# Cross-attention sync queue: a serialised crossbar-transpose DMA ahead of the first key, value and output-weight loads

A Trainium2 kernel in raw Bass, reviewed for correctness before it was run.

## The reference

~~~python
import numpy as np
import jax
import jax.numpy as jnp
def _softmax(x, axis=-1):
    return jax.nn.softmax(x, axis=axis)
def _gelu(x):
    return jax.nn.gelu(x, approximate=True)
def _silu(x):
    return jax.nn.silu(x)
def _sigmoid(x):
    return jax.nn.sigmoid(x)
def _layernorm(x, axis=-1, eps=1e-05):
    m = jnp.mean(x, axis=axis, keepdims=True)
    v = jnp.var(x, axis=axis, keepdims=True)
    return (x - m) / jnp.sqrt(v + eps)
def _scatter_add(tgt, idx, src, axis=0):
    return tgt.at[idx].add(src)
def _segment_sum(src, seg, n):
    return jax.ops.segment_sum(src, seg, n)
kernel_name = 'mk_decoder_postln_d1_seqx_r8_eb2bc0'
def setup_inputs(seed: int=0):
    np.random.seed(seed)
    _w = jnp.asarray
    def _rec_inputs():
        import jax
        import jax.numpy as jnp
        _rk = jax.random.key(seed)
        x = -0.0005207 + 1.001 * jax.random.normal(jax.random.fold_in(_rk, 1), (2, 256, 512), jnp.float32)
        _lenS = 256 - jax.random.randint(jax.random.fold_in(_rk, 7), (2,), 0, max(1, 256 // 4) + 1, jnp.int32)
        _lenS2 = 512 - jax.random.randint(jax.random.fold_in(_rk, 8), (2,), 0, max(1, 512 // 4) + 1, jnp.int32)
        _ctx_4096P = jax.random.normal(jax.random.fold_in(_rk, 11), (2, 16, 512), jnp.float32)
        _ctx_4096c = jax.random.dirichlet(jax.random.fold_in(_rk, 511), 0.3 * jnp.ones((16,), jnp.float32), (2, 512))
        _ctx_4096t = jnp.einsum('bsk,bkd->bsd', _ctx_4096c, _ctx_4096P)
        _ctx_4096t = _ctx_4096t * jax.lax.rsqrt(jnp.mean(jnp.square(_ctx_4096t)) + 1e-12) * 0.953939
        ctx_4096 = -0.00010331 + 0.999899 * (_ctx_4096t + 0.3 * jax.random.normal(jax.random.fold_in(_rk, 611), (2, 512, 512), jnp.float32))
        return (x, ctx_4096)
    x, ctx_4096 = _rec_inputs()
    def _L0_attn_setup():
        import jax, jax.numpy as jnp
        import numpy as np
        import math
        HIDDEN = 512
        NUM_HEADS = 32
        HEAD_DIM = HIDDEN // NUM_HEADS
        SCALE = 1.0 / HEAD_DIM
        def _alibi_slopes(n_heads: int) -> np.ndarray:
            cp2 = 2 ** math.floor(math.log2(n_heads))
            base = 2 ** (-2 ** (-(math.log2(cp2) - 3)))
            slopes = base ** np.arange(1, cp2 + 1, dtype=np.float32)
            if cp2 != n_heads:
                extra_base = 2 ** (-2 ** (-(math.log2(2 * cp2) - 3)))
                n_rem = min(cp2, n_heads - cp2)
                extra = extra_base ** np.arange(1, 1 + 2 * n_rem, 2, dtype=np.float32)
                slopes = np.concatenate([slopes, extra])
            return slopes.astype(np.float32)
        key = jax.random.key(seed)
        k1, k2, k3, k4, k5 = jax.random.split(key, 5)
        B, S = (2, 256)
        return {'hidden_states': jax.random.normal(k1, (B, S, HIDDEN), dtype=jnp.float32), 'w_attn': jax.random.normal(k2, (HIDDEN, 3 * HIDDEN), dtype=jnp.float32) * 0.02, 'b_attn': jnp.zeros((3 * HIDDEN,), dtype=jnp.float32), 'w_proj': jax.random.normal(k3, (HIDDEN, HIDDEN), dtype=jnp.float32) * 0.02, 'b_proj': jnp.zeros((HIDDEN,), dtype=jnp.float32)}
    _L0_attn_all = _L0_attn_setup()
    _L0_attn_in = {k: v for k, v in _L0_attn_all.items() if k in ('w_attn', 'b_attn', 'w_proj', 'b_proj')}
    del _L0_attn_all
    def _L0_xattn_setup():
        import jax, jax.numpy as jnp
        import numpy as np
        HEADS = 32
        KV_HEADS = 8
        HEAD_DIM = 128
        EPS = 1e-06
        def rms_norm(x, w):
            var = jnp.mean(jnp.square(x.astype(jnp.float32)), axis=-1, keepdims=True)
            return (x.astype(jnp.float32) * jax.lax.rsqrt(var + EPS)).astype(x.dtype) * w
        key = jax.random.key(seed)
        ks = jax.random.split(key, 6)
        bsz, n_lat, seq, hidden = (8, 64, 512, 512)
        return {'latents': jax.random.normal(ks[0], (bsz, n_lat, hidden), jnp.float32), 'context': jax.random.normal(ks[1], (bsz, seq, hidden), jnp.float32), 'Wq': jax.random.normal(ks[2], (hidden, HEADS * HEAD_DIM), jnp.float32) * 0.02, 'Wk': jax.random.normal(ks[3], (hidden, KV_HEADS * HEAD_DIM), jnp.float32) * 0.02, 'Wv': jax.random.normal(ks[4], (hidden, KV_HEADS * HEAD_DIM), jnp.float32) * 0.02, 'Wo': jax.random.normal(ks[5], (HEADS * HEAD_DIM, hidden), jnp.float32) * 0.02, 'q_norm_w': jnp.ones((HEAD_DIM,), jnp.float32), 'k_norm_w': jnp.ones((HEAD_DIM,), jnp.float32)}
    _L0_xattn_all = _L0_xattn_setup()
    _L0_xattn_in = {k: v for k, v in _L0_xattn_all.items() if k in ('Wq', 'Wk', 'Wv', 'Wo', 'q_norm_w', 'k_norm_w')}
    del _L0_xattn_all
    def _L0_ffn_setup():
        import jax, jax.numpy as jnp
        import numpy as np
        B, L, H, Dh, M = (4, 256, 16, 32, 128)
        D = H * Dh
        key = jax.random.key(seed)
        kx, ku, kd, kp = jax.random.split(key, 4)
        x = jax.random.normal(kx, (B, L, D), dtype=jnp.float32)
        up = jax.random.normal(ku, (H, Dh, M), dtype=jnp.float32)
        down = jax.random.normal(kd, (H, M, Dh), dtype=jnp.float32)
        perm = jax.random.permutation(kp, D)
        return {'x': x, 'up': up, 'down': down, 'perm': perm}
    _L0_ffn_all = _L0_ffn_setup()
    _L0_ffn_in = {k: v for k, v in _L0_ffn_all.items() if k in ('up', 'down', 'perm')}
    del _L0_ffn_all
    return {'x': x, 'ctx_4096': ctx_4096, 'L0_attn_w_attn': _L0_attn_in['w_attn'], 'L0_attn_b_attn': _L0_attn_in['b_attn'], 'L0_attn_w_proj': _L0_attn_in['w_proj'], 'L0_attn_b_proj': _L0_attn_in['b_proj'], 'L0_xattn_Wq': _L0_xattn_in['Wq'], 'L0_xattn_Wk': _L0_xattn_in['Wk'], 'L0_xattn_Wv': _L0_xattn_in['Wv'], 'L0_xattn_Wo': _L0_xattn_in['Wo'], 'L0_xattn_q_norm_w': _L0_xattn_in['q_norm_w'], 'L0_xattn_k_norm_w': _L0_xattn_in['k_norm_w'], 'L0_ffn_up': _L0_ffn_in['up'], 'L0_ffn_down': _L0_ffn_in['down'], 'L0_ffn_perm': _L0_ffn_in['perm']}
def reference(x, ctx_4096, L0_attn_w_attn, L0_attn_b_attn, L0_attn_w_proj, L0_attn_b_proj, L0_xattn_Wq, L0_xattn_Wk, L0_xattn_Wv, L0_xattn_Wo, L0_xattn_q_norm_w, L0_xattn_k_norm_w, L0_ffn_up, L0_ffn_down, L0_ffn_perm):
    import jax
    import jax.numpy as jnp
    def _L0_attn_ref(hidden_states, w_attn, b_attn, w_proj, b_proj):
        import jax, jax.numpy as jnp
        import numpy as np
        import math
        HIDDEN = 512
        NUM_HEADS = 32
        HEAD_DIM = HIDDEN // NUM_HEADS
        SCALE = 1.0 / HEAD_DIM
        def _alibi_slopes(n_heads: int) -> np.ndarray:
            cp2 = 2 ** math.floor(math.log2(n_heads))
            base = 2 ** (-2 ** (-(math.log2(cp2) - 3)))
            slopes = base ** np.arange(1, cp2 + 1, dtype=np.float32)
            if cp2 != n_heads:
                extra_base = 2 ** (-2 ** (-(math.log2(2 * cp2) - 3)))
                n_rem = min(cp2, n_heads - cp2)
                extra = extra_base ** np.arange(1, 1 + 2 * n_rem, 2, dtype=np.float32)
                slopes = np.concatenate([slopes, extra])
            return slopes.astype(np.float32)
        B, S, _ = hidden_states.shape
        H, D = (NUM_HEADS, HEAD_DIM)
        qkv = hidden_states @ w_attn + b_attn
        q, k, v = jnp.split(qkv, 3, axis=-1)
        q = q.reshape(B, S, H, D)
        k = k.reshape(B, S, H, D)
        v = v.reshape(B, S, H, D)
        scores = jnp.einsum('bqhd,bkhd->bhqk', q, k) * SCALE
        slopes = jnp.asarray(_alibi_slopes(H))
        pos = jnp.arange(S)
        rel = pos[None, :] - pos[:, None]
        bias = slopes[:, None, None] * rel[None, :, :]
        causal = rel <= 0
        scores = jnp.where(causal[None, None], scores + bias[None], -jnp.inf)
        attn = jax.nn.softmax(scores, axis=-1)
        out = jnp.einsum('bhqk,bkhd->bqhd', attn, v).reshape(B, S, HIDDEN)
        return out @ w_proj + b_proj
    def _L0_xattn_ref(latents, context, Wq, Wk, Wv, Wo, q_norm_w, k_norm_w):
        import jax, jax.numpy as jnp
        import numpy as np
        HEADS = 32
        KV_HEADS = 8
        HEAD_DIM = 128
        EPS = 1e-06
        def rms_norm(x, w):
            var = jnp.mean(jnp.square(x.astype(jnp.float32)), axis=-1, keepdims=True)
            return (x.astype(jnp.float32) * jax.lax.rsqrt(var + EPS)).astype(x.dtype) * w
        bsz, q_len, hidden = latents.shape
        kv = jnp.concatenate([context, latents], axis=1)
        kv_len = kv.shape[1]
        groups = HEADS // KV_HEADS
        q = (latents @ Wq).reshape(bsz, q_len, HEADS, HEAD_DIM).transpose(0, 2, 1, 3)
        k = (kv @ Wk).reshape(bsz, kv_len, KV_HEADS, HEAD_DIM).transpose(0, 2, 1, 3)
        v = (kv @ Wv).reshape(bsz, kv_len, KV_HEADS, HEAD_DIM).transpose(0, 2, 1, 3)
        q = rms_norm(q, q_norm_w)
        k = rms_norm(k, k_norm_w)
        qg = q.reshape(bsz, KV_HEADS, groups, q_len, HEAD_DIM)
        scale = 1.0 / np.sqrt(HEAD_DIM)
        scores = jnp.einsum('bhgqd,bhkd->bhgqk', qg, k) * scale
        probs = jax.nn.softmax(scores.astype(jnp.float32), axis=-1).astype(q.dtype)
        out = jnp.einsum('bhgqk,bhkd->bhgqd', probs, v)
        out = out.reshape(bsz, HEADS, q_len, HEAD_DIM).transpose(0, 2, 1, 3)
        out = out.reshape(bsz, q_len, HEADS * HEAD_DIM)
        return out @ Wo
    def _L0_ffn_ref(x, up, down, perm):
        import jax, jax.numpy as jnp
        import numpy as np
        B, L, H, Dh, M = (4, 256, 16, 32, 128)
        D = H * Dh
        b, l, Dm = x.shape
        h, d = (up.shape[0], up.shape[1])
        unperm = jnp.argsort(perm)
        t = x.reshape(b * l, Dm)
        t = t[:, perm]
        t = t.reshape(b * l, h, d)
        t = jnp.einsum('bhd,hdm->bhm', t, up)
        t = jax.nn.gelu(t, approximate=False)
        t = jnp.einsum('bhm,hmd->bhd', t, down)
        t = t.reshape(b * l, h * d)
        t = t[:, unperm]
        out = t.reshape(b, l, Dm)
        return out
    x = _layernorm(x + _L0_attn_ref(x, L0_attn_w_attn, L0_attn_b_attn, L0_attn_w_proj, L0_attn_b_proj), axis=-1)
    x = _layernorm(x + _L0_xattn_ref(x, ctx_4096, L0_xattn_Wq, L0_xattn_Wk, L0_xattn_Wv, L0_xattn_Wo, L0_xattn_q_norm_w, L0_xattn_k_norm_w), axis=-1)
    x = _layernorm(x + _L0_ffn_ref(x, L0_ffn_up, L0_ffn_down, L0_ffn_perm), axis=-1)
    return x
_drawn_inputs = setup_inputs
def setup_inputs(seed=0):
    import zlib
    import numpy as np
    out = dict(_drawn_inputs(seed))
    spreads = {'L0_attn_b_attn': (0.0, 0.1),
     'L0_attn_b_proj': (0.0, 0.1),
     'L0_xattn_q_norm_w': (1.0, 0.6),
     'L0_xattn_k_norm_w': (1.0, 0.6)}
    factors = {}
    for name, (base, spread) in spreads.items():
        noise = np.random.default_rng([zlib.crc32(name.encode()), seed]).standard_normal(out[name].shape)
        drawn = base * np.exp(spread * noise) if base else spread * noise
        out[name] = jnp.asarray(drawn.astype(out[name].dtype))
    for name, factor in factors.items():
        out[name] = (out[name] * factor).astype(out[name].dtype)
    return out
~~~

## The kernel before

This version passed the check below.

Parts that the change does not touch are left out, as marked.

~~~python
from contextlib import ExitStack
import concourse.bass as bass
from concourse import mybir
P = 128
ALU = mybir.AluOpType
ACT = mybir.ActivationFunctionType
AX = mybir.AxisListType
F32 = mybir.dt.float32
F32R = mybir.dt.float32r
I32 = mybir.dt.int32
B, S, D = 2, 256, 512
TOK = B * S
TT = TOK // P
KT = D // P
C = 512
CT = C // P
LN_EPS = 1e-5
SA_HEADS, SA_DIM = 32, 16
SA_SCALE = 1.0 / SA_DIM
SLOPES = [2.0 ** (-(h + 1) / 4) for h in range(SA_HEADS)]
MASKED = -1e36
XH, KVH, HD = 32, 8, 128
GRP = XH // KVH
KEYS = C + S
KTL = KEYS // P
HALF = KEYS // 2
X_SCALE = float(HD) ** -0.5
RMS_EPS = 1e-6
FH, FD, FM = 16, 32, 128
HPT = P // FD
# ... lines 31 to 36 left out
class Tensors:
    def __init__(self, nc, ctx):
        self.nc, self.ctx = nc, ctx
    def sb(self, name, shape, dt=F32):
        return self.ctx.enter_context(self.nc.sbuf_tensor(name, shape, dt))
    def sem(self, name):
        return self.ctx.enter_context(self.nc.semaphore(name))
HB = SA_HEADS * B
PER_TILE = P // SA_DIM
LT = S // P
ROWS = B * (CT + LT)
PARTS = 8
QUAD = 4
UT = 4
QUADS = [(b, m, odd) for b in range(B) for m in range(KT) for odd in range(2)]
NQ = len(QUADS)
# ... lines 53 to 148 left out
def self_attention_and_keys(nc, d, k):
    with ExitStack() as ctx:
# ... lines 151 to 156 left out
        SLOT = (0, 1, 2, 3, 0, 1, 2)
        ON_VECTOR, ON_POOL = (0, 1, 2, 4, 6, 8), (3, 5, 7)
        padded = [v[:].rearrange("p t (g e) -> p t g e", e=2 * SA_DIM) for v in (k.q_sq, k.q)]
        NCOLS = 3 * KT + 2
# ... lines 161 to 213 left out
        ORDER = order_of_work()
        GH = KVH // 2
        RING, GROUPS = (4, 7), (5, 6)
# ... lines 217 to 299 left out
        def _(pool):
            nc.gpsimd.memset(ident[:], 0.0).then_inc(const, 1)
            nc.gpsimd.iota(rel, [[1, S]], base=-P, channel_multiplier=-1,
                           allow_small_or_imprecise_dtypes=True).then_inc(const, 1)
            pool.wait_ge(const, 2)
            nc.gpsimd.affine_select(out=ident[:], in_=ident[:], compare_op=ALU.not_equal, fill=1.0, base=0,
# ... lines 306 to 653 left out
        def _(pe):
# ... lines 655 to 708 left out
            def scores(c):
# ... lines 710 to 716 left out
                for qt in range(LT):
                    for i in range(QUAD):
                        r = slice(32 * i, 32 * (i + 1))
                        last = nc.tensor.matmul(bank[:, i, qt * P:(2 * qt + 1) * P],
                                                qT[r, m, b * S + qt * P:b * S + (qt + 1) * P],
                                                keys[r, m, b * S:b * S + (qt + 1) * P], start=True, stop=True)
                        if qt == LT - 1:
                            last.then_inc(s_ps, 1)
            def transposes(c, i):
                pe.wait_ge(norm_made, 2 * (QUAD * c + i + 1))
                drained("T", (c, i))
                for j in range(3):
                    last = nc.tensor.transpose(bank[:, bank_of("T", (c, i)), tokens(j)], s_sb[:, c % 2, i, tokens(j)], ident[:])
                last.then_inc(pt_ps, 1)
            def weigh_values(n):
                b, m, _ = QUADS[2 * n]
                at = bank_of("PV", n)
                pe.wait_ge(pt_out, 2 * QUAD * (n + 1))
                drained("PV", n)
                for odds in range(2):
                    for kt in range(LT):
                        for i in range(QUAD):
                            last = nc.tensor.matmul(bank[32 * i:32 * (i + 1), at, kt * P:S],
                                                    padded[odds][:, 2 * b + kt, QUAD * m + i, :],
                                                    pT[:, odds, i, 2 * kt * P:(2 + kt) * P],
                                                    start=odds == 0 and kt == 0, stop=odds == 1 and kt == LT - 1)
                last.then_inc(o_ps, 1)
            def context_transposes(n):
                pe.wait_ge(c_in, 16 * (n + 1))
                drained("CT", n)
                for i in range(KT):
                    last = nc.tensor.transpose(bank[:, bank_of("CT", n), tokens(i)], c_raw[:, tokens(i)], ident[:])
                last.then_inc(ct_ps, 1)
            def key_transposes(n, g):
                pe.wait_ge(knrm_made, 2 * n + g + 1)
                drained("KT", (n, g))
                for h in range(GH):
                    last = nc.tensor.transpose(bank[:, bank_of("KT", (n, g)), tokens(h)], k_rows[:, GH * g + h, :], ident[:])
                last.then_inc(kt_ps, 1)
            def part(n, r):
                if n == ROWS:
                    return
                if r % 2 == 0:
                    drained("part", (n, r))
                    if n == 0 and 3 + r // 2 in ON_POOL:
                        pe.wait_ge(late_los, KT * (ON_POOL.index(3 + r // 2) + 1))
                    elif n == 0:
                        pe.wait_ge(w_los, KT * (ON_VECTOR.index(3 + r // 2) + 1))
                if n < B * CT:
                    if r == 0:
                        pe.wait_ge(ct_lo, n + 1)
                    rows_hi, rows_lo = cT_hi[:, n % 2, :, :], cT_lo[:, n % 2, :, :]
                else:
                    if r == 0:
                        pe.wait_ge(x1t_lo, n - B * CT + 1)
                    w = tokens(n - B * CT)
                    rows_hi, rows_lo = xT_hi[:, :, w], xT_lo[:, :, w]
                slot = SLOT[3 + r // 2]
                for i in range(2 * (r % 2), 2 * (r % 2) + 2):
                    last = three_passes(nc, bank[:, bank_of("part", (n, r)), :], rows_hi[:, i, :], rows_lo[:, i, :],
                                        w_hi[:, slot, i, :], w_lo[:, slot, i, :], i == 0, i == KT - 1)
                if r % 2:
                    last.then_inc(g_ps, 1)
            for what, a in ORDER:
                if what == "V":
                    values(a)
                elif what == "S":
                    scores(a)
                elif what == "T":
                    transposes(*a)
                elif what == "PV":
                    weigh_values(a)
                elif what == "CT":
                    context_transposes(a)
                elif what == "KT":
                    key_transposes(*a)
                elif what == "part":
                    part(*a)
                elif what == "Y":
                    j, half = a
                    if half == 0:
                        pe.wait_ge(late_los, 3 * KT)
                        pe.wait_ge(at_lo, KT * (j // LT + 1))
                        drained("Y", a)
                    for i in (2 * half, 2 * half + 1):
                        last = three_passes(nc, bank[:, bank_of("Y", j), :], xT_hi[:, i, tokens(j)], xT_lo[:, i, tokens(j)],
                                            k.wq_hi[:, i, :], k.wq_lo[:, i, :], i == 0, i == KT - 1)
                    if half:
                        last.then_inc(y_ps, 1)
                elif what == "XT":
                    pe.wait_ge(x1_made, a + 1)
                    drained("XT", a)
                    for i in range(KT):
                        last = nc.tensor.transpose(bank[:, bank_of("XT", a), tokens(i)], x[:, a, i * P:(i + 1) * P], ident[:])
                    last.then_inc(x1t_ps, 1)
                elif what == "Q":
                    pe.wait_ge(x1t_lo, a + 1)
                    if a == 0:
                        pe.wait_ge(s_out, QUAD * NQ)
                        pe.wait_ge(w_los, 6 * KT)
                    for i in range(KT):
                        last = three_passes(nc, bank[:, a, :], xT_hi[:, i, tokens(a)], xT_lo[:, i, tokens(a)],
                                            k.wq_hi[:, i, :], k.wq_lo[:, i, :], i == 0, i == KT - 1)
                    last.then_inc(q_ps, 1)
                elif what == "QT":
                    pe.wait_ge(q_rows_out, a + 1)
                    drained("QT", a)
                    for g in range(GRP):
                        last = nc.tensor.transpose(bank[:, bank_of("QT", a), tokens(g)], k.q[:, a, g * HD:(g + 1) * HD], ident[:])
                    last.then_inc(k.ring_full, 1)
                elif what == "XS":
                    g, tt, _ = first_tile(a)
                    if a == 0:
                        pe.wait_ge(k.ring_out, 2)
                        pe.wait_ge(k.k_split, 2)
                        pe.wait_ge(ss_part, 4 * GRP)
                    elif a >= 2:
                        pe.wait_ge(k.exp_made, a - 1)
                    for a_hi, k_part, start, stop in ((k.qT_hi, k.k_hi, True, False), (k.qT_hi, k.k_lo, False, False),
                                                      (k.qT_lo, k.k_hi, False, True)):
                        for p in range(2):
                            last = nc.tensor.matmul(bank[:, 2 * (a % 2) + p, 0:HALF], a_hi[:, g, tokens(tt)],
                                                    k_part[:, 0, half_keys(p)], start=start, stop=stop)
                    last.then_inc(k.s_full, 1)
UNITS = 2 * B
TILES = UNITS * UT
PIECE = 4
RING = 3
FILLERS = ((("W", 2), ("QT", 2), ("QT", 3), ("W", 3)),
           (("Q", 0), None, None, ("Q", 1)),
           (("Q", 2), ("QT", 0), ("QT", 1), ("W", 0)),
           (("Q", 3), None, None, ("W", 1)))
LAST_FILLERS = ((("W", 2), ("QT", 2), ("QT", 3), None),
                (("W", 3), None, None, None),
                (None, None, None, ("W", 0)),
                (None, None, None, ("W", 1)))
class Turn:
    BEFORE = 2
    EACH = UNITS * KTL + 2 * TT + TT
    def __init__(self, i, first=False, more=True, ahead=True):
        self.i, self.first, self.more, self.ahead = i, first, more, ahead
        begin, shift = (self.BEFORE, 0) if first else (self.BEFORE - 2 + self.EACH * i, self.BEFORE - 2)
        shift = self.BEFORE if first else shift
        self.use, self.bank = {}, {}
        n = 0
        for s in range(UNITS):
            for what, a in self.tensor_order(s):
                if what in ("T", "Q", "QT", "W"):
                    self.use[s, what, a] = begin + n
                    self.bank[s, what, a] = 4 + (shift + n) % RING
                    n += 1
        self.end = begin + n
        self.pieces = 2 + 4 * PIECE * i - (0 if more else PIECE)
    def fillers(self, s):
        kept = []
        for f in (FILLERS if self.more else LAST_FILLERS)[s]:
            from_before = s == 0 and f is not None and f[0] == "W"
            of_next = f is not None and (f[0] == "Q" or s == 2 and f[0] == "QT")
            kept.append(None if from_before and self.first or of_next and not self.more else f)
        return kept
    def scored(self, s):
        return self.more or s < UNITS - 1
    def tensor_order(self, s):
        f = self.fillers(s)
        order = [("T", 0), ("S", 0), ("T", 1), f[0], f[1], ("T", 2), ("O", 0), ("S", 1), ("T", 3), ("O", 1),
                 ("S", 2), ("T", 4), ("O", 2), ("S", 3), ("T", 5), ("O", 3), f[2], f[3], ("O", 4), ("O", 5)]
        if not self.scored(s):
            order.append(order.pop(-3))
        return [e for e in order if e is not None and (e[0] != "S" or self.scored(s))]
    def scalar_order(self, s):
        f = self.fillers(s)
        order = [("T", 0), ("T", 1), ("E", 0), f[0], f[1], ("T", 2), ("T", 3), ("E", 1), ("T", 4), ("E", 2),
                 ("T", 5), ("E", 3), f[2], f[3], ("O", 0)]
        return [e for e in order if e is not None and (e[0] != "E" or self.scored(s))]
    def vector_order(self, s):
        f = self.fillers(s)
        order = [("T", 0), ("M", 0), ("T", 1), ("I", 0), f[0], f[1], ("T", 2), ("M", 1), ("T", 3), ("M", 2), ("I", 1),
                 ("T", 4), ("M", 3), ("I", 2), ("T", 5), ("I", 3), f[2], f[3], ("O", 0)]
        if not self.scored(s):
            order.append(order.pop(-2))
        return [e for e in order if e is not None and (e[0] not in "MI" or self.scored(s))]
assert Turn.EACH % RING == 0
def cross_attention(nc, d, k):
    with ExitStack() as ctx:
        t = Tensors(nc, ctx)
        k_raw = (k.k_raw0, t.sb("xk_raw1", [P, KEYS]))
        v_hi = t.sb("xv_hi", [P, B, KEYS], F32R)
        v_lo = t.sb("xv_lo", [P, B, KEYS], F32R)
        wq_raw, wq_hi, wq_lo = k.wq_raw, k.wq_hi, k.wq_lo
        wo_hi = t.sb("wo_hi", [P, GRP, D], F32R)
        wo_lo = t.sb("wo_lo", [P, GRP, D], F32R)
        q, q_sq, q_ss, q_ms, q_inv, q_rms, minus_half = k.q, k.q_sq, k.q_ss, k.q_ms, k.q_inv, k.q_rms, k.minus_half
        pT_hi = t.sb("pT_hi", [P, KTL, UT * P], F32R)
        pT_lo = t.sb("pT_lo", [P, KTL, UT * P], F32R)
        oT_hi = t.sb("oT_hi", [P, GRP, TOK], F32R)
        oT_lo = t.sb("oT_lo", [P, GRP, TOK], F32R)
        wo_raw = t.sb("wo_raw", [P, GRP, D])
        x, bank, ident = k.x, k.bank, k.ident
        qT_hi, qT_lo, k_hi, k_lo, v_raw = k.qT_hi, k.qT_lo, k.k_hi, k.k_lo, k.v_raw
        prob, mx, nm, rsum, rinv = k.prob, k.mx, k.nm, k.rsum, k.rinv
        k_in, v_in = k.k_in, k.v_in
        wq_in, wo_in = t.sem("wq_in"), t.sem("wo_in")
        piece_hi = t.sem("piece_hi")
        k_split, ring_full, ring_out = k.k_split, k.ring_full, k.ring_out
        v_split, wq_split, wo_split = t.sem("xv_split"), k.wq_split, t.sem("wo_split")
        q_out, qt_his = t.sem("xq_out"), k.qt_his
        ss_part, ms_made = t.sem("ss_part"), t.sem("ms_made")
        first_values_hi = t.sem("first_values_hi")
        flag, begun = k.flag, t.sem("begun")
        inv_made, rms_made = t.sem("inv_made"), t.sem("rms_made")
        s_full, mx_made, nm_made = k.s_full, k.mx_made, k.nm_made
        exp_made, rinv_made, prob_made = k.exp_made, k.rinv_made, k.prob_made
        pt_his = t.sem("pt_his")
        o_full, o_his, o_out = t.sem("o_full"), t.sem("o_his"), t.sem("o_out")
        x_stats, x_mv, var_made, rstd_made, x2_made = (t.sem("x_stats"), t.sem("x_mv"), t.sem("x_var"), t.sem("x_rstd"),
                                                       t.sem("x2_made"))
        perm_in, index_made, perm_made, matrix_made = (t.sem("perm_in"), t.sem("index_made"), t.sem("perm_made"),
                                                       t.sem("matrix_made"))
        perm_row_i, perm_row, index_row = wq_raw[:, 0, :].bitcast(I32), wq_raw[:, 1, :], wq_raw[:, 2, :]
        perm_cols_i, perm_cols = wq_raw[:, 3, 0:KT].bitcast(I32), wq_raw[:, 3, KT:2 * KT]
        index_col = wq_raw[:, 3, 2 * KT:3 * KT]
        block = ctx.enter_context(nc.Block())
        def turns(eng, body):
            body(Turn(0, first=True))
            with eng.Fori(1, KVH - 2) as i:
                body(Turn(i))
            body(Turn(KVH - 2, ahead=False))
            body(Turn(KVH - 1, more=False, ahead=False))
        def first_bank(use):
            return 4 + use % RING
        last_use = Turn(KVH - 1, more=False, ahead=False).end
        last_banks = [4 + (last_use + r) % RING for r in range(2)]
        def tile_of(u, j):
            return 2 * (u % 2) + j // 2, 2 * (u // 2) + j % 2
        def column(u, j):
            g, tt = tile_of(u, j)
            return slice(tt * GRP + g, tt * GRP + g + 1)
        def columns(b):
            return slice(2 * b * GRP, 2 * (b + 1) * GRP)
        @block.sync
        def _(sp):
            wq_view = d["Wq"].rearrange("(k p) (h n) -> h p k n", p=P, n=D)
            wo_view = d["Wo"].rearrange("(h g p) n -> h p g n", p=HD, g=GRP)
            def load_keys(b, i):
                sp.dma_start(k_raw[b][:], k.kT_dram[i, :, b * KEYS:(b + 1) * KEYS]).then_inc(k_in[b], 16)
            def load_values(b, i):
                sp.dma_start(v_raw[:, b, :], k.v_dram[i, :, b * KEYS:(b + 1) * KEYS]).then_inc(v_in[b], 16)
            def load_wq(i):
                sp.dma_start(wq_raw[:], wq_view[i, :, :, :]).then_inc(wq_in, 16)
            def load_wo(i):
                sp.dma_start(wo_raw[:], wo_view[i, :, :, :]).then_inc(wo_in, 16)
            sp.wait_ge(k.v_store, 16 * ROWS)
            sp.wait_ge(k.k_store, 16 * ROWS)
            load_keys(1, 0)
            load_values(1, 0)
            load_wo(0)
            sp.wait_ge(k_split, 2)
            load_keys(0, 1)
            sp.wait_ge(v_split, 2)
            load_values(0, 1)
            sp.wait_ge(k_split, 4)
            load_keys(1, 1)
            sp.wait_ge(wq_split, PIECE)
            load_wq(2)
            def this_head(i):
                sp.wait_ge(v_split, PIECE * i + 4)
                load_values(1, i + 1)
                sp.wait_ge(wo_split, PIECE * i + PIECE)
                load_wo(i + 1)
            def next_head(i):
                sp.wait_ge(k_split, PIECE * i + 6)
                load_keys(0, i + 2)
                sp.wait_ge(v_split, PIECE * i + 6)
                load_values(0, i + 2)
                sp.wait_ge(k_split, PIECE * i + 8)
                load_keys(1, i + 2)
            with sp.Fori(0, KVH - 3) as i:
                this_head(i)
                next_head(i)
                sp.wait_ge(wq_split, PIECE * i + 2 * PIECE)
                load_wq(i + 3)
            this_head(KVH - 3)
            next_head(KVH - 3)
            this_head(KVH - 2)
            sp.wait_ge(wq_split, PIECE * (KVH - 1))
            sp.dma_start(perm_row_i, d["perm"].rearrange("(a n) -> a n", a=1).to_broadcast([P, D])).then_inc(perm_in, 16)
            sp.dma_start(perm_cols_i, d["perm"].rearrange("(k p) -> p k", p=P), allow_slow_non_contiguous=True)\
                .then_inc(perm_in, 16)
        @block.gpsimd
        def _(pool):
            awaited = pool.alloc_register("awaited")
            def wait_alone(sem, value):
                if not isinstance(value, int):
                    pool.reg_mov(awaited, value)
                    value = awaited
                pool.wait_ge(begun, 1)
                pool.wait_ge(sem, value)
            def split(hi, lo, raw, count, done):
                nc.gpsimd.tensor_scalar(hi, raw, 1.0, 1.0, ALU.mult, ALU.mult).then_inc(piece_hi, 1)
                pool.wait_ge(piece_hi, count + 1)
                nc.gpsimd.tensor_tensor(lo, raw, f32(hi), ALU.subtract).then_inc(done, 1)
            def keys(b, piece, i, count):
                w = slice(piece * HALF, (piece + 1) * HALF)
                wait_alone(k_in[b], 16 * i + 16)
                split(k_hi[:, b, w], k_lo[:, b, w], k_raw[b][:, w], count, k_split)
            def values(b, piece, i, count):
                w = slice(piece * HALF, (piece + 1) * HALF)
                wait_alone(v_in[b], 16 * i + 16)
                split(v_hi[:, b, w], v_lo[:, b, w], v_raw[:, b, w], count, v_split)
            def query_weights(piece, i, count):
                wait_alone(wq_in, 16 * i - 16)
                split(wq_hi[:, piece, :], wq_lo[:, piece, :], wq_raw[:, piece, :], count, wq_split)
            def output_weights(piece, i, count):
                wait_alone(wo_in, 16 * i + 16)
                split(wo_hi[:, piece, :], wo_lo[:, piece, :], wo_raw[:, piece, :], count, wo_split)
            def inverse_rms(b, i):
                pool.wait_ge(ms_made, 2 * i + b - 1)
                nc.gpsimd.tensor_tensor(q_inv[:, columns(b)], q_ms[:, columns(b)], minus_half[:, columns(b)], ALU.pow)\
                    .then_inc(inv_made, 1)
            def norm(n, s):
                wait_alone(rinv_made, n + 1)
                nc.gpsimd.tensor_scalar(prob[:, s, :], prob[:, s, :], rinv[:, s:s + 1], 1.0, ALU.mult, ALU.mult)\
                    .then_inc(prob_made, 1)
            def body(turn):
                i, c = turn.i, turn.pieces
                def norms(s, tiles):
                    for j in tiles:
                        norm(TILES * i + UT * (s + 1) + j, UT * ((s + 1) % 2) + j)
                if turn.first:
                    norms(0, (0, 1))
                    keys(1, 0, 0, 0)
                    norms(0, (2,))
                    keys(1, 1, 0, 1)
                    norms(0, (3,))
                    values(1, 0, i, c)
                else:
                    norms(0, (0,))
                    wait_alone(o_full, UNITS * i)
                    values(1, 0, i, c)
                    norms(0, (1, 2, 3))
                values(1, 1, i, c + 1)
                if not turn.first:
                    wait_alone(ring_full, turn.use[0 if turn.more else 1, "W", 3] + 1)
                for p in range(2):
                    output_weights(p, i, c + 2 + p)
                norms(1, (0,))
                output_weights(2, i, c + 4)
                norms(1, (1, 2, 3))
                output_weights(3, i, c + 5)
                if turn.more:
                    for p in range(2):
                        keys(0, p, i + 1, c + 6 + p)
                norms(2, (0,))
                if turn.more:
                    wait_alone(o_full, UNITS * i + 2)
                    values(0, 0, i + 1, c + 8)
                norms(2, (1, 2, 3))
                if turn.more:
                    inverse_rms(0, i + 1)
                    values(0, 1, i + 1, c + 9)
                    for p in range(2):
                        keys(1, p, i + 1, c + 10 + p)
                    norms(3, (0,))
                    if turn.ahead:
                        wait_alone(ring_full, turn.use[3, "Q", 3] + 1)
                        query_weights(0, i + 2, c + 12)
                    norms(3, (1, 2, 3))
                    inverse_rms(1, i + 1)
                    if turn.ahead:
                        for p in range(1, PIECE):
                            query_weights(p, i + 2, c + 12 + p)
            turns(pool, body)
            nc.gpsimd.iota(index_row, [[1, D]], base=0, channel_multiplier=0,
                           allow_small_or_imprecise_dtypes=True).then_inc(index_made, 1)
            nc.gpsimd.iota(index_col, [[P, KT]], base=0, channel_multiplier=1,
                           allow_small_or_imprecise_dtypes=True).then_inc(index_made, 1)
            pool.wait_ge(perm_in, 32)
            nc.gpsimd.tensor_copy(perm_row, perm_row_i).then_inc(perm_made, 1)
            nc.gpsimd.tensor_copy(perm_cols, perm_cols_i).then_inc(perm_made, 1)
            pool.wait_ge(index_made, 2)
            pool.wait_ge(perm_made, 2)
            for i in range(KT):
                nc.gpsimd.tensor_scalar(k.gather[:, i, :], perm_row, index_col[:, i:i + 1], None, ALU.is_equal)\
                    .then_inc(matrix_made, 1)
                nc.gpsimd.tensor_scalar(k.scatter[:, i, :], index_row, perm_cols[:, i:i + 1], None, ALU.is_equal)\
                    .then_inc(matrix_made, 1)
            for i in range(TT):
                pool.wait_ge(var_made, i + 1)
                nc.gpsimd.tensor_tensor(k.rstd[:, i:i + 1], k.var[:, i:i + 1], minus_half[:, 0:1], ALU.pow)\
                    .then_inc(rstd_made, 1)
        @block.scalar
        def _(act):
            def take_queries(tt, use, at):
                act.wait_ge(ring_full, use + 1)
                nc.scalar.activation(q[:, tt, :], bank[:, at, :], ACT.Copy).then_inc(q_out, 1)
            def split_queries(tt, use, at):
                act.wait_ge(ring_full, use + 1)
                nc.scalar.activation(qT_hi[:, :, tt * P:(tt + 1) * P], bank[:, at, :].rearrange("p (g t) -> p g t", g=GRP),
                                     ACT.Copy).then_inc(qt_his, 1)
            def exponentials(n, u, j, at):
                s = UT * (u % 2) + j
                act.wait_ge(nm_made, n + 1)
                nc.scalar.activation(prob[:, s, :].rearrange("p (a e) -> p a e", a=2),
                                     bank[:, at:at + 2, 0:HALF], ACT.Exp, bias=nm[:, s:s + 1],
                                     scale=q_rms[:, column(u, j)], accum_out=rsum[:, s:s + 1]).then_inc(exp_made, 1)
            act.wait_ge(v_in[0], 16)
            for p in range(2):
                w = slice(p * HALF, (p + 1) * HALF)
                nc.scalar.activation(v_hi[:, 0, w], v_raw[:, 0, w], ACT.Copy).then_inc(first_values_hi, 1)
            def body(turn):
                i = turn.i
                for s in range(UNITS):
                    for what, a in turn.scalar_order(s):
                        if what == "E":
                            exponentials(TILES * i + UT * (s + 1) + a, (s + 1) % UNITS, a, 2 * (a % 2))
                        elif what == "T":
                            act.wait_ge(ring_full, turn.use[s, what, a] + 1)
                            nc.scalar.activation(pT_hi[:, a, :], bank[:, turn.bank[s, what, a], :], ACT.Copy)\
                                .then_inc(pt_his, 1)
                        elif what == "Q":
                            take_queries(a, turn.use[s, what, a], turn.bank[s, what, a])
                        elif what == "QT":
                            split_queries(a, turn.use[s, what, a], turn.bank[s, what, a])
                        elif what == "O":
                            act.wait_ge(o_full, UNITS * i + s + 1)
                            g, rows = 2 * (s % 2), slice(s // 2 * S, (s // 2 + 1) * S)
                            nc.scalar.activation(oT_hi[:, g:g + 2, rows], bank[:, 7, :].rearrange("p (g t) -> p g t", g=2),
                                                 ACT.Copy).then_inc(o_his, 1)
            turns(act, body)
        @block.vector
        def _(dve):
            nc.vector.memset(flag[:], 0.0).then_inc(begun, 1)
            def sum_squares(tt, i, use, at):
                dve.wait_ge(q_out, TT * i + tt + 1 - TT)
                for g in range(GRP):
                    w = slice(g * HD, (g + 1) * HD)
                    nc.vector.tensor_tensor_reduce(out=q_sq[:, tt, w], in0=bank[:, at, w], in1=q[:, tt, w],
                                                   scale=1.0, scalar=0.0, op0=ALU.mult, op1=ALU.add,
                                                   accum_out=q_ss[:, tt * GRP + g:tt * GRP + g + 1])\
                        .then_inc(ring_out if g == GRP - 1 else ss_part, 1)
                if tt % 2:
                    dve.wait_ge(ss_part, (GRP - 1) * (TT * i + tt + 1 - TT))
                    dve.wait_ge(ring_out, use + 1)
                    nc.vector.tensor_scalar(q_ms[:, columns(tt // 2)], q_ss[:, columns(tt // 2)], 1.0 / HD, RMS_EPS,
                                            ALU.mult, ALU.add).then_inc(ms_made, 1)
            def query_scales(b, i):
                dve.wait_ge(inv_made, 2 * i + b - 1)
                nc.vector.tensor_scalar(q_rms[:, columns(b)], q_inv[:, columns(b)], X_SCALE, None, ALU.mult)\
                    .then_inc(rms_made, 1)
                dve.wait_ge(rms_made, 2 * i + b - 1)
            def split_queries(tt, i, at):
                dve.wait_ge(qt_his, TT * i + tt + 1)
                w = slice(tt * P, (tt + 1) * P)
                nc.vector.tensor_tensor(qT_lo[:, :, w], bank[:, at, :].rearrange("p (g t) -> p g t", g=GRP),
# ... lines 1171 to 1241 left out
        def _(pe):
# ... lines 1243 to 1259 left out
            def scores(n, u, j, at):
                g, tt = tile_of(u, j)
                b, w = u // 2, slice(tt * P, (tt + 1) * P)
                pe.wait_ge(exp_made, n - 1)
                for a_hi, k_part, start, stop in ((qT_hi, k_hi, True, False), (qT_hi, k_lo, False, False),
                                                  (qT_lo, k_hi, False, True)):
                    for c in range(2):
                        last = nc.tensor.matmul(bank[:, at + c, 0:HALF], a_hi[:, g, w],
# ... lines 1268 to 1331 left out
def feed_forward(nc, d, k):
    with ExitStack() as ctx:
# ... lines 1334 to 1362 left out
        Y_BANK = (4, 0, 1, 4)
        Z_BANK = (2, 3, 5, 6)
# ... lines 1365 to 1462 left out
        def _(pe):
# ... lines 1464 to 1477 left out
            def up_products(i):
# ... lines 1479 to 1485 left out
                if i == 3:
                    pe.wait_ge(y_lo, 1)
                for weights, rows, first, last in ((up_hi, tT_hi, True, False), (up_lo, tT_hi, False, False),
                                                   (up_hi, tT_lo, False, True)):
                    for r in range(HPT):
                        q = slice(FD * r, FD * (r + 1))
# ... lines 1492 to 1495 left out
            def down_products(i):
# ... lines 1497 to 1499 left out
                for r in range(HPT):
                    last = nc.tensor.matmul(bank[FD * r:FD * (r + 1), Y_BANK[i], :], down[:, i, r, :], hid[:, i, r, :],
                                            start=True, stop=True)
                last.then_inc(y_ps, 1)
            def scatter_group(i, js):
# ... lines 1505 to 1512 left out
            def residual(js):
                pe.wait_ge(ident_out, 1)
                pe.wait_ge(res_los, TT)
                for j in js:
                    nc.tensor.matmul(bank[:, Z_BANK[j], :], ident_r[:], res_hi[:, j, :], start=True, stop=False)
                    nc.tensor.matmul(bank[:, Z_BANK[j], :], ident_r[:], res_lo[:, j, :], start=False, stop=False)
            for b in range(B):
# ... lines 1520 to 1566 left out
def build(nc, d):
    with ExitStack() as ctx:
# ... lines 1569 to 1594 left out
        k.bank = ctx.enter_context(nc.psum_tensor("bank", [P, 8, 512], F32))
        k.kT_dram = nc.dram_tensor("kT_by_head", [KVH, HD, B * KEYS], F32, kind="Internal").ap()
        k.v_dram = nc.dram_tensor("v_by_head", [KVH, P, B * KEYS], F32, kind="Internal").ap()
# ... lines 1598 to 1602 left out
_INS = {"x": "x", "ctx": "ctx_4096", "w_attn": "L0_attn_w_attn", "b_attn": "L0_attn_b_attn",
# ... lines 1604 to 1606 left out
def kernel(**inputs):
# ... lines 1608 to 1612 left out
    for name, given in _INS.items():
        a = np.ascontiguousarray(inputs[given])
        arrays[f"in_{name}"] = a
        d[name] = nc.dram_tensor(f"in_{name}", a.shape, mybir.dt.from_np(a.dtype), kind="ExternalInput").ap()
    d["out"] = nc.dram_tensor("out", (B, S, D), F32, kind="ExternalOutput").ap()
# ... lines 1618 to 1620 left out
~~~

## The change

The change adds a semaphore `tsem` and issues one 128×128 two-byte DMA transpose on the sync queue before the cross-attention loads begin. It reads the first 64 fp32 columns of `q[:, 0, :]` through a bf16 view and writes the head of `k_raw[1]`. The queue waits for full completion before `load_keys(1, 0)` fills that buffer with the real keys. The arithmetic of the kernel is meant to stay as it was.

~~~diff
--- before.py
+++ after.py
@@ -914,8 +914,9 @@
         x, bank, ident = k.x, k.bank, k.ident
         qT_hi, qT_lo, k_hi, k_lo, v_raw = k.qT_hi, k.qT_lo, k.k_hi, k.k_lo, k.v_raw
         prob, mx, nm, rsum, rinv = k.prob, k.mx, k.nm, k.rsum, k.rinv
         k_in, v_in = k.k_in, k.v_in
+        tsem = t.sem('tsem')
         wq_in, wo_in = t.sem("wq_in"), t.sem("wo_in")
         piece_hi = t.sem("piece_hi")
         k_split, ring_full, ring_out = k.k_split, k.ring_full, k.ring_out
         v_split, wq_split, wo_split = t.sem("xv_split"), k.wq_split, t.sem("wo_split")
@@ -966,8 +967,10 @@
             def load_wo(i):
                 sp.dma_start(wo_raw[:], wo_view[i, :, :, :]).then_inc(wo_in, 16)
             sp.wait_ge(k.v_store, 16 * ROWS)
             sp.wait_ge(k.k_store, 16 * ROWS)
+            sp.dma_start(k_raw[1][:].bitcast(mybir.dt.bfloat16)[:, 0:128], q[:, 0, :].bitcast(mybir.dt.bfloat16)[:, 0:128], transpose=True).then_inc(tsem, 16)
+            sp.wait_ge(tsem, 16)
             load_keys(1, 0)
             load_values(1, 0)
             load_wo(0)
             sp.wait_ge(k_split, 2)
~~~

## The check

The check is the build for the chip, then a run in the instruction-level simulator with its race detector on. The run must end, and the outputs must be finite and agree with the reference within bounds. The ways it can end:

A. it passes
B. a data race: two accesses to the same memory (SBUF, PSUM or DRAM) that nothing orders, a PSUM bank conflict among them
C. a semaphore race: a wait that different increments can meet, or an increment or clear that is not ordered with a wait and can change what the wait sees
D. deadlock or hang: instructions wait on each other for ever, whether the build finds the cycle, the simulator stops, or the run times out
E. NaN or inf turns up in an output or on the way
F. wrong values: finite, but they differ from the reference by more than the check allows
G. a read of memory that was never written or still holds another tile's data, or an access out of bounds
H. the build refuses the kernel: no space, an operand or instruction that the hardware rules do not allow, or a check of the builder such as low-precision accumulation
I. the chip stops the program with an error

## The review, before the run

**Destination, `k_raw[1]`.** The transpose writes 128 bf16 values, 256 bytes, in each of 128 partitions. `load_keys(1, 0)` then writes all of `k_raw[1][:]`, 768 fp32 per partition, so no transposed byte survives. The two writes are ordered by `sp.wait_ge(tsem, 16)`. A DMA's full increment is 16, and nothing else increments `tsem`, so the wait means that all the data has landed. The first reader is the pool's `keys(1, 0, 0, 0)`, which waits for `k_in[1]` at 16. Only the later load raises that semaphore. The transpose does not increment `k_in[1]`, so every later count `16 * i + 16` is unchanged.

**Memory inherited from the earlier block.** `xk_raw1` may lie over self-attention buffers. The new write follows the same `v_store` and `k_store` waits as the load that already wrote there, and it covers a subset of that load's bytes. It adds no new exposure.

**Source, read after write.** `q[:, 0, :]` holds the head-0 query rows, which the earlier block writes and its `QT` transposes read. The sync queue has no direct wait on that writer, but the end of the earlier block orders the two. The old code already relied on that boundary: ScalarE writes the fresh tensor `v_hi` after waiting only on `v_in[0]`, in memory that may have just been released. The source is therefore initialised and ordered, provided the block end joins the engines.

**Source, write after read.** This is the dangerous direction. ScalarE overwrites `q[:, 0, :]` in `take_queries`, reached through `("Q", 0)` in unit s=1 of the first turn. `scalar_order(1)` is T0, T1, E0, then Q0.
- E0 there is the exponential of unit 2, for which `b = u // 2 = 1`. It waits on `nm_made`, which follows the scores of unit 2.
- Those scores read `k_hi[:, 1]`, which the pool writes only after `k_in[1] >= 16`.
- That load was issued after `tsem` reached 16.

The read is thus complete before Q0 can write. PE also reads `q`, but two reads do not conflict.

**Deadlock.** The transpose waits on nothing that depends on this block's loads. `tsem` is waited on once, outside both the `Fori` loop and the helper functions, and all later thresholds stand. Moving the three loads behind the transpose only delays them.

**Transpose rules.** The Trainium skill's DMA page asks for a HWDGE issuer, an SBUF destination, a two-byte dtype, a partition count that is a multiple of 16 and 32-byte alignment. Here the issuer is `nc.sync`, the view is bf16, the shape is 128×128 and both operands start at the head of a row. The same page warns about two transposing streams in flight together. Every other transpose in the code shown is a `nc.tensor.transpose`, and this one is waited for at once. An SBUF source is less firmly settled than the destination. The bitcast from four bytes to two also differs from the same-size bitcasts shown, such as `.bitcast(I32)`. Either could be refused by the builder.

**Numerics.** The result is discarded, so wrong values need a missed overwrite, and there is none. The low half of an fp32 value read as bf16 has an all-ones exponent about once in 256. Of the 8192 low halves, roughly 32 will look like NaN or inf. This matters only if the simulator tests a DMA's bf16 view for finiteness. A transpose moves bits and computes nothing, and the fp32 keys replace them before any engine reads the buffer.

**Space.** One extra semaphore is taken, and there is no new SBUF or PSUM allocation.

**Least trusted place.** The transpose line itself deserves the least trust: the bf16 view of fp32 SBUF data, for builder acceptance first and finite checks second. The ordering around it is closed.

Chances: A 0.60, B 0.07, C 0.02, D 0.03, E 0.11, F 0.02, G 0.03, H 0.10, I 0.02.

Forecast: A

## The result

The version produced NaN or inf.

~~~text
NonfiniteError: q_rows has 29 nan elements, 0.177001953125%
~~~

## The repair

A later version passed the same check. Against the failing version:

~~~diff
--- before.py
+++ after.py
@@ -962,19 +962,19 @@
                 sp.dma_start(k_raw[b][:], k.kT_dram[i, :, b * KEYS:(b + 1) * KEYS]).then_inc(k_in[b], 16)
             def load_values(b, i):
                 sp.dma_start(v_raw[:, b, :], k.v_dram[i, :, b * KEYS:(b + 1) * KEYS]).then_inc(v_in[b], 16)
             def load_wq(i):
                 sp.dma_start(wq_raw[:], wq_view[i, :, :, :]).then_inc(wq_in, 16)
             def load_wo(i):
                 sp.dma_start(wo_raw[:], wo_view[i, :, :, :]).then_inc(wo_in, 16)
             sp.wait_ge(k.v_store, 16 * ROWS)
             sp.wait_ge(k.k_store, 16 * ROWS)
-            sp.dma_start(k_raw[1][:].bitcast(mybir.dt.bfloat16)[:, 0:128], q[:, 0, :].bitcast(mybir.dt.bfloat16)[:, 0:128], transpose=True).then_inc(tsem, 16)
+            sp.dma_start(k_raw[1][:].bitcast(mybir.dt.uint16)[:, 0:128], q[:, 0, :].bitcast(mybir.dt.uint16)[:, 0:128], transpose=True).then_inc(tsem, 16)
             sp.wait_ge(tsem, 16)
             load_keys(1, 0)
             load_values(1, 0)
             load_wo(0)
             sp.wait_ge(k_split, 2)
             load_keys(0, 1)
             sp.wait_ge(v_split, 2)
             load_values(0, 1)
             sp.wait_ge(k_split, 4)
~~~

## Why

**The fault.** The added transpose reads fp32 data through a two-byte float type: `q[:, 0, :].bitcast(mybir.dt.bfloat16)[:, 0:128]`. Here `q` is `k.q`, fp32 rows with 512 values per partition for each token tile. The view splits each of the first 64 fp32 values into two bf16 elements, giving 128 elements in each of 128 partitions.

**The size in the message.** The message counts 29 NaN elements and calls them 0.177001953125%. Then 29 / 0.00177001953125 = 16384 = 128 × 128. That is exactly the element count of the bf16 view, so the tested object is one operand of this transpose. The name `q_rows` points to the source. The destination is declared as `"xk_raw1"`, and the semaphore `q_rows_out` guards the PE reads of `k.q`.

**Where 29 comes from.** The high half of an fp32 number keeps its sign, its eight exponent bits and seven mantissa bits. If the fp32 value is finite, that half is finite as bf16, so the 8192 high halves contribute no NaN.

The 8192 low halves are the last sixteen mantissa bits. Read as bf16, eight of those bits act as an exponent. A 16-bit pattern is NaN when those eight are all ones and the seven bits below are not all zero. That is 2 × 127 = 254 patterns out of 65536.

If the low bits are close to uniform, the expected count is 8192 × 254 / 65536, about 31.8, with a spread of about 5.6. The observed 29 fits. The expected number of infinities is 0.25, and the message reports only NaN. The chance that such data would hold no NaN at all is about e^-32.

**Order of events.** The sync queue passes its waits on `k.v_store` and `k.k_store` and issues the transpose. The simulator tests the operand under its declared dtype, finds NaN and raises `NonfiniteError`. No query value was bad: the same fp32 rows went through the version before the change, which passed.

**The repair.** The only changed line replaces `mybir.dt.bfloat16` by `mybir.dt.uint16` in both bitcasts. An integer view has no NaN patterns, so the test has nothing to reject. The bytes read, the bytes written, the shape and the semaphore are as before.

The repair does not clean any data, because none was corrupt. It removes a false description of the data. In that sense it cures the fault rather than hiding a real NaN: the moved bits are never used as floats, and `load_keys(1, 0)` overwrites them after `sp.wait_ge(tsem, 16)`.

The repaired version keeps `tsem`, its wait, the SBUF source, the destination and the place in the queue, and it passed. Ordering, deadlock, builder acceptance of the SBUF-to-SBUF transpose and the reuse of `k_raw[1]` are therefore not the cause.

**Not settled.** The line that gives `k.q` its name is left out, so equating it with `q_rows` is an inference, though a strong one. Whether the simulator would apply the same test to a plain bf16 copy, or to the destination as well, is not run.

## On a chip

Probably only the checker objects. The skill's page on DMA describes the crossbar transpose as reordering data, and the code overwrites all of `k_raw[1]` with `load_keys(1, 0)` before any engine reads it, so the NaN-looking patterns would go nowhere. That page names bf16 and fp16 as the two-byte types of the transpose, so the `uint16` form is not confirmed for a chip. No chip run of either version is shown.

## The review in hindsight

The review named the cause and chose another letter. It found the right line, the right view and nearly the right count: "Of the 8192 low halves, roughly 32 will look like NaN or inf."

The step that went wrong came next: "This matters only if the simulator tests a DMA's bf16 view for finiteness. A transpose moves bits and computes nothing". It used the fact that the move does no arithmetic to discount a test on operands. Here the test followed the declared dtype: the same bytes failed as bf16 and passed as `uint16`, in a move that does no arithmetic either way. Nothing in the code argued that a DMA operand would be exempt.

The review's own number should have raised the stakes. With about 32 expected, at least one NaN was practically certain. Once the kernel built, E hung on a single unknown, whether the operand is tested, yet E received 0.11 against 0.60 for A. "Numerics. The result is discarded, so wrong values need a missed overwrite" answers case F. It is no answer to a value that is non-finite on the way, which the review raised next and then discounted.

Its ordering, semaphore and deadlock arguments reached the right conclusions: the repaired version keeps all of that and passed. The closing choice of the bf16 view as least trusted was correct, but builder acceptance was put ahead of the finite check.

## What to carry to other kernels

When wide data is bitcast to a narrower float only to move bytes, the low halves of fp32 values become arbitrary bf16 patterns, about one in 258 of them NaN if the low bits are close to uniform. The simulator here rejected such an operand on a DMA transpose, although the result was dead and the fp32 values were finite. Consider an integer view of the same width for bit movement, and check that the instruction takes that dtype on the chip; `uint16` passed the check here with the same bytes. If a count shows that NaN patterns are certain to be present, "the result is thrown away" does not close the question.
